# A change to a kernel

A Trainium2 kernel in raw Bass for eight cores. Each change is traced through the code before it is run; then its result is given, and at the end why.

## The inputs

From the reference program:

~~~python
kernel_name = 'mk_decoder_preln_d2_seqx_r4_1bd807'
~~~

The reference program's inputs, by name, type and shape, before any split over the cores:

~~~text
x: float32 [8, 256, 256]
ctx_1024: float32 [8, 77, 256]
mask_1x1xSxS2_fk1: float32 [1, 1, 256, 77]
L0_attn_w_qkv: float32 [768, 256]
L0_attn_b_qkv: float32 [768]
L0_attn_qn_w: float32 [16]
L0_attn_kn_w: float32 [16]
L0_attn_w_proj: float32 [256, 256]
L0_attn_b_proj: float32 [256]
L0_xattn_Wq: float32 [256, 256]
L0_xattn_Wk: float32 [256, 256]
L0_xattn_Wv: float32 [256, 256]
L0_xattn_gq: float32 [16]
L0_xattn_bq: float32 [16]
L0_xattn_gk: float32 [16]
L0_xattn_bk: float32 [16]
L0_xattn_Wo: float32 [256, 256]
L0_xattn_bo: float32 [256]
L0_ffn_centroids: float32 [16, 256]
L0_ffn_expert_biases: float32 [16]
L0_ffn_Wr: float32 [16, 256, 256]
L0_ffn_br: float32 [16, 256]
L0_ffn_Ws: float32 [2, 256, 256]
L0_ffn_bs: float32 [2, 256]
L1_attn_Wq: float32 [256, 256]
L1_attn_bq: float32 [256]
L1_attn_Wk: float32 [256, 256]
L1_attn_bk: float32 [256]
L1_attn_Wv: float32 [256, 256]
L1_attn_bv: float32 [256]
L1_attn_Wo: float32 [256, 256]
L1_attn_bo: float32 [256]
L1_attn_head_mask: float32 [16]
L1_xattn_wq_w: float32 [256, 256]
L1_xattn_wq_b: float32 [256]
L1_xattn_wk_w: float32 [256, 256]
L1_xattn_wk_b: float32 [256]
L1_xattn_wv_w: float32 [256, 256]
L1_xattn_wv_b: float32 [256]
L1_xattn_dense_w: float32 [256, 256]
L1_xattn_dense_b: float32 [256]
L1_ffn_sim_matrix: float32 [256, 8]
L1_ffn_gates: float32 [8]
L1_ffn_q_proj: float32 [8, 256, 128]
L1_ffn_k_proj: float32 [8, 256, 128]
L1_ffn_v_proj: float32 [8, 256, 128]
L1_ffn_o_proj: float32 [8, 128, 256]
~~~

## The kernel

This version passes the check below. Parts that the changes do not touch are left out, as marked.

~~~python
import numpy as np
from contextlib import ExitStack
import concourse.bass as bass
from concourse import mybir
fp32 = mybir.dt.float32
fp32r = mybir.dt.float32r
bf16 = mybir.dt.bfloat16
ALU = mybir.AluOpType
ACT = mybir.ActivationFunctionType
AX = mybir.AxisListType
CORES = 8
S, C = 256, 256
SK = 77
H, DH = 16, 16
P = 128
T = S // P
# ... lines 17 to 22 left out
N_ROUTED, N_ATTN = 16, 8
# ... lines 24 to 33 left out
    engine.nop(nofuse=True)
# ... lines 35 to 41 left out
class Norm:
# ... lines 43 to 69 left out
    def centre_parts(self, dve, bank, t):
        nc, shared = self.nc, self.shared
        nc.vector.scalar_tensor_tensor(shared.xc[:, t], bank[:, 0:C], bank[:, C:C + 1], shared.xc[:, t], ALU.add, ALU.add).then_inc(shared.xc_done, 1)
    def add_x(self, dve, t):
        x = self.shared.x
        self.nc.vector.tensor_tensor(x[:, t, :], self.parts[t][:, 0:C], x[:, t, :], ALU.add).then_inc(self.x_added, 1)
    def wait_added(self, engine, t):
        engine.wait_ge(self.x_added, t + 1)
    def scale(self, pool):
        nc, shared = self.nc, self.shared
        for t in range(T):
            n = self.tiles + t + 1
            pool.wait_ge(shared.moments_done, n)
            nc.gpsimd.tensor_scalar(shared.var_eps[:, t:t + 1], shared.mean_var[:, t, 1:2], LN_EPS, None, ALU.add).then_inc(shared.var_eps_done, 1)
# ... lines 84 to 86 left out
    def scale_quickly(self, act, t):
# ... lines 88 to 91 left out
        nc.scalar.activation(shared.rstd[:, t:t + 1], shared.var_eps[:, t:t + 1], ACT.Exp, scale=-0.5).then_inc(shared.rstd_done, 1)
# ... lines 93 to 97 left out
    def transposed(self, act, bank, t):
        act.wait_ge(self.shared.xc_t_in_psum, self.tiles + t + 1)
        self.nc.scalar.activation(self.shared.xc_t[:, :, tile(t)], bank, ACT.Copy).then_inc(self.shared.xc_t_done, 1)
# ... lines 101 to 116 left out
def maxima_until(n):
    return MAXIMA_ORDER.index(n) + 1
def self_attention(nc, shared, name, norm, following, wqkv, wo, wait_weights, wait_late, wait_values, columns=None, values_bias=None, biases=None,
# ... lines 120 to 122 left out
    with ExitStack() as ctx:
        def sb(n, shape, dt=fp32):
            return ctx.enter_context(nc.sbuf_tensor(f"{name}_{n}", shape, dt))
        def ps(n, shape, dt=fp32):
            return ctx.enter_context(nc.psum_tensor(f"{name}_{n}", shape, dt))
        def signal(n):
            shared.signals.append(nc.alloc_semaphore(f"{name}_{n}"))
            return shared.signals[-1]
# ... lines 131 to 203 left out
        def sync(sp):
            if opening:
                opening.sync(sp)
            if start_others:
                start_others(sp)
        def gpsimd(pool):
            if opening:
                opening.gpsimd(pool)
                norm.scale(pool)
# ... lines 213 to 224 left out
            if not normed:
                wait_values(pool)
                pool.wait_ge(v_copied, 1)
                nc.gpsimd.tensor_tensor(v[:, :, :, 0:DH], v[:, :, :, 0:DH],
                                        values_bias.rearrange("p (h d) -> p h d", d=DH).unsqueeze(1).broadcast_to([P, T, H, DH]), ALU.add).then_inc(v_done, 1)
# ... lines 230 to 232 left out
        def tensor(pe):
# ... lines 234 to 257 left out
            def wait_max_place(n):
                if n in BEFORE_IN_PLACE:
                    pe.wait_ge(max_done, maxima_until(BEFORE_IN_PLACE[n]))
                elif n == 0 and normed:
                    wait_copied(pe)
                elif n <= 1:
                    norm.wait_transposed(pe, T - 1)
                elif n == 4:
                    pe.wait_ge(q_t_done, 1)
                elif n == 5:
# ... lines 268 to 274 left out
            def wait_scores(heads_of):
                for n in heads_of:
# ... lines 277 to 279 left out
                    elif n < 13:
# ... lines 281 to 324 left out
            def weigh(g):
# ... lines 326 to 328 left out
                elif g < G - 1:
# ... lines 330 to 411 left out
        def scalar(act):
# ... lines 413 to 415 left out
            def head_rms(t):
                act.wait_ge(ms_done, t + 1)
                nc.scalar.activation(head_ln[:, t, :], head_ms[:, t, :], ACT.Ln, bias=shared.rms_eps[:, :], scale=1.0 / DH)\
                    .then_inc(ln_ms_done, 1)
                act.wait_ge(ln_ms_done, t + 1)
                nc.scalar.activation(head_rs[:, t, :], head_ln[:, t, :], ACT.Exp, scale=-0.5).then_inc(head_rs_done, 1)
            def copy_q(m):
                if normed:
                    act.wait_ge(q_t_in_psum, CT * (T - 1) + m + 1)
                    nc.scalar.activation(q_t[:, m, :], q_t_bank[m], ACT.Copy).then_inc(q_t_done, 1)
# ... lines 426 to 428 left out
            def copy_keys(e):
                if normed:
                    act.wait_ge(k_t_in_psum, CT * T)
                    act.wait_ge(key_gain_done, 1)
                    nc.scalar.activation(k_t[e][:, 1, :], k_t_bank[1], ACT.Copy, scale=key_gain[:, e:e + 1]).then_inc(k_t_done[1], 1)
                else:
                    act.wait_ge(k_t_in_psum, CT)
                    nc.scalar.activation(k_t[e][:, 1, :], k_t_bank[1], ACT.Identity, bias=columns[:, 1, 1 + e:2 + e],
                                         scale=shared.parity[:, e:e + 1]).then_inc(k_t_done[1], 1)
            def copy_values():
                act.wait_ge(v_in_psum, T)
                act.wait_ge(v_ones_done, 1)
                nc.scalar.activation(v[:, :, :, 0:DH], v_bank[:, :, :].rearrange("p t (h d) -> p t h d", d=DH), ACT.Copy).then_inc(v_copied, 1)
            def copy_max_rows(g):
                act.wait_ge(max_rows_in_psum, g + 1)
                nc.scalar.activation(max_rows[:, g, :], max_rows_bank, ACT.Copy).then_inc(max_rows_done, 1)
            def exponentials(n):
                act.wait_ge(scores_in_psum[n % HG], n // HG + 1)
                nc.scalar.activation(probs[:, n], score_place[n][:, :, :], ACT.Exp, scale=SCALE).then_inc(probs_done, 1)
            def reciprocal(g):
# ... lines 449 to 451 left out
                nc.scalar.activation(den[:, g], log_den[:, g], ACT.Exp, scale=-1.0).then_inc(recip_done, 1)
# ... lines 453 to 500 left out
        def vector(dve):
            def projected(t):
                dve.wait_ge(qk_in_psum, t + 1)
                norm.wait_scaled(dve, t)
                nc.vector.scalar_tensor_tensor(qk[:, t], qk_bank[t][:, :, :], rstd[:, t:t + 1], biases[:, 0:2 * C].rearrange("p (a c) -> p a c", a=2),
                                               ALU.mult, ALU.add).then_inc(qk_done, 1)
            def mean_squares(t):
                dve.wait_ge(sq_done, t + 1)
                nc.vector.tensor_reduce(head_ms[:, t, :], qk_sq[:, t].rearrange("p (h d) -> p h d", d=DH), AX.X, ALU.add)\
# ... lines 510 to 515 left out
            def values(t):
                dve.wait_ge(v_in_psum, T)
                dve.wait_ge(v_ones_done, 1)
                nc.vector.scalar_tensor_tensor(v[:, t, :, 0:DH], v_bank[:, t, :].rearrange("p (h d) -> p h d", d=DH), rstd[:, t:t + 1],
                                               biases[:, 2 * C:3 * C].rearrange("p (h d) -> p h d", d=DH), ALU.mult, ALU.add).then_inc(v_done, 1)
            def copy_keys(e):
# ... lines 522 to 525 left out
                else:
                    dve.wait_ge(k_t_in_psum, 1)
                    nc.vector.tensor_scalar(k_t[e][:, 0, :], k_t_bank[0], shared.parity[:, e:e + 1], columns[:, 0, 1 + e:2 + e],
                                            ALU.mult, ALU.add).then_inc(k_t_done[0], 1)
# ... lines 530 to 603 left out
def negative_means(nc, dve, wo, sums, sums_done, means_done):
    nc.vector.tensor_reduce(sums[:, :], wo[:, :, 0:C], AX.X, ALU.add).then_inc(sums_done, 1)
    dve.wait_ge(sums_done, 1)
    nc.vector.tensor_scalar(wo[:, :, C], sums[:, :], -1.0 / C, None, ALU.mult).then_inc(means_done, 1)
def finish_layer(nc, dve, x, out_bank, out_in_psum, x_done, following):
# ... lines 609 to 613 left out
    for t in range(T):
        dve.wait_ge(out_in_psum, t + 1)
        nc.vector.tensor_tensor(x[:, t, :], out_bank[t][:, 0:C], x[:, t, :], ALU.add).then_inc(x_done, 1)
# ... lines 617 to 620 left out
class NormedContextKeys:
    def __init__(self, nc, shared, name, wkv, wq, wait, wait_wq, gain, offset):
        self.wait, self.wait_wq = wait, wait_wq
# ... lines 624 to 633 left out
    def copy(self, act, bank):
        act.wait_ge(self.in_psum, 1)
        self.nc.scalar.activation(self.shared.ctx_kv[0:SK, :], bank[0:SK, :], ACT.Copy).then_inc(self.copied, 1)
    def prepare(self, pool):
# ... lines 638 to 649 left out
        def sum_heads(out, src, n):
            halves = shared.ctx_halves[0:n, 0:src.shape[1], :]
            half = DH // 2
            step(ops.tensor_tensor(halves, src[:, :, 0:half], src[:, :, half:DH], ALU.add))
            while half > 2:
                half //= 2
                step(ops.tensor_tensor(halves[:, :, 0:half], halves[:, :, 0:half], halves[:, :, half:2 * half], ALU.add))
            step(ops.tensor_tensor(out, halves[:, :, 0], halves[:, :, 1], ALU.add))
# ... lines 658 to 667 left out
        step(ops.tensor_scalar(sums, sums, 1.0 / DH, LN_EPS, ALU.mult, ALU.add))
# ... lines 669 to 682 left out
    def copy_keys(self, act, bank):
        act.wait_ge(self.k_t_in_psum, 1)
        for e in range(2):
            self.nc.scalar.activation(self.k_t[:, e, :, :], bank, ACT.Identity, bias=self.offset[:, e:e + 1], scale=self.gain[:, e:e + 1])\
# ... lines 687 to 691 left out
class ContextKeys:
    def __init__(self, nc, shared, name, wkv, wait, columns, values_bias):
        self.nc, self.shared, self.wkv, self.wait, self.columns, self.values_bias = nc, shared, wkv, wait, columns, values_bias
# ... lines 695 to 708 left out
    def copy(self, dve, bank):
        dve.wait_ge(self.in_psum, 1)
        for m in range(CT):
            for e in range(2):
                self.nc.vector.tensor_scalar(self.k_t[:, e, m, :], bank[:, m * SK:(m + 1) * SK], self.shared.parity[:, e:e + 1],
                                             self.columns[:, m, 1 + e:2 + e], ALU.mult, ALU.add).then_inc(self.copied, 1)
# ... lines 715 to 718 left out
def cross_attention(nc, shared, name, norm, following, keys, wq, wo, wait_late, columns, mask=None, at_start=None, at_end=None, w_split=None, router=None, attention_weights=None,
# ... lines 720 to 723 left out
    with ExitStack() as ctx:
        def sb(n, shape, dt=fp32):
            return ctx.enter_context(nc.sbuf_tensor(f"{name}_{n}", shape, dt))
        def ps(n, shape, dt=fp32):
            return ctx.enter_context(nc.psum_tensor(f"{name}_{n}", shape, dt))
        def signal(n):
            shared.signals.append(nc.alloc_semaphore(f"{name}_{n}"))
            return shared.signals[-1]
# ... lines 732 to 793 left out
        def shift(engine, g):
            flat = "p t h s -> p (t h) s"
            return engine.tensor_tensor(shifted[:, g].rearrange(flat), masked_scores[:, g].rearrange(flat),
                                        neg_max[:, g].rearrange("p t h -> p (t h)").unsqueeze(2).broadcast_to([P, T * HG, SK]), ALU.add)
        def sync(sp):
            pass
        def gpsimd(pool):
# ... lines 801 to 811 left out
            else:
                norm.scale(pool)
# ... lines 814 to 945 left out
        def scalar(act):
            def square(t):
                act.wait_ge(q_in_psum, t + 1)
                norm.wait_scaled(act, t)
                nc.scalar.activation(q_sq[:, t, :], q_bank[t][:, 0:C], ACT.Square, scale=rstd[:, t:t + 1]).then_inc(sq_done, 1)
            def head_norm(t):
                act.wait_ge(ss_done, t + 1)
                nc.scalar.activation(head_ln[:, t, :], head_ss[:, t, :], ACT.Ln, bias=shared.ln_eps[:, :], scale=1.0 / DH).then_inc(ln_done, 1)
                act.wait_ge(ln_done, t + 1)
                nc.scalar.activation(head_rs[:, t, :], head_ln[:, t, :], ACT.Exp, scale=-0.5).then_inc(head_rs_done, 1)
# ... lines 956 to 958 left out
            def sigmoids(g):
                act.wait_ge(scores_in_psum[g], 1)
                nc.scalar.activation(probs[:, heads(g), :], key_scores[g], ACT.Sigmoid, scale=SCALE).then_inc(probs_done, 1)
# ... lines 962 to 964 left out
            def reciprocals(n, first, last):
# ... lines 966 to 968 left out
                nc.scalar.activation(den[:, first:last], log_den[:, first:last], ACT.Exp, scale=-1.0).then_inc(recip_done, 1)
# ... lines 970 to 985 left out
            else:
# ... lines 987 to 998 left out
                nc.scalar.activation(q_t[:, 1, :], q_t_bank[1], ACT.Identity, scale=columns[:, 0:1], bias=columns[:, 1:2]).then_inc(q_t_done[1], 1)
# ... lines 1000 to 1003 left out
        def vector(dve):
            def sum_squares(t):
                dve.wait_ge(sq_done, t + 1)
                nc.vector.tensor_reduce(head_ss[:, t, :], q_sq[:, t].rearrange("p (h d) -> p h d", d=DH), AX.X, ALU.add).then_inc(ss_done, 1)
# ... lines 1008 to 1012 left out
            def copy_q(m):
                if masked:
                    dve.wait_ge(q_in_psum, m + 1)
                    nc.vector.tensor_scalar(q_t[:, m, :], q_t_bank[m], columns[:, m, 0:1], None, ALU.add).then_inc(q_t_done[m], 1)
                else:
                    dve.wait_ge(q_t_in_psum, CT * (T - 1) + m + 1)
                    nc.vector.tensor_scalar(q_t[:, m, :], q_t_bank[m], columns[:, 0:1], columns[:, 1:2], ALU.mult, ALU.add).then_inc(q_t_done[m], 1)
            def mask_scores(g, t):
                dve.wait_ge(scores_in_psum[g], t + 1)
                nc.vector.scalar_tensor_tensor(masked_scores[:, g, t], token_scores[g][:, t], SCALE,
                                               mask[:, t, :].unsqueeze(1).broadcast_to([P, HG, SK]), ALU.mult, ALU.add).then_inc(masked_done, 1)
# ... lines 1024 to 1033 left out
            def copy_attn(g):
                dve.wait_ge(attn_in_psum, g + 1)
                nc.vector.tensor_scalar(attn[:, g], attn_bank[g], shared.bias_row, None, ALU.add).then_inc(attn_done, 1)
# ... lines 1037 to 1076 left out
class ExpertWeights:
    def __init__(self, nc, weights, high, low, wait):
        self.nc, self.weights, self.high, self.low, self.wait = nc, weights, high, low, wait
        self.high_done = nc.alloc_semaphore("f0_w_high_done")
        self.low_done = nc.alloc_semaphore("f0_w_low_done")
    def round_high(self, act, pair):
        self.nc.scalar.activation(self.high[pair], self.weights[pair], ACT.Copy).then_inc(self.high_done, 1)
# ... lines 1084 to 1087 left out
def shared_and_routed_experts(nc, shared, name, norm, following, wait_weights, wait_shared, w_split, centroids, bias, ws, wb, at_end):
    x = shared.x
    PAIRS = N_ROUTED // 2
    USES = PAIRS * T
    order = [(pair, t) for pair in range(PAIRS - 2) for t in range(T)] + [(pair, t) for t in range(T) for pair in (PAIRS - 2, PAIRS - 1)]
    added_until = {use: max([n for n in range(use) if order[n][1] == order[use][1]], default=-1) + 1 for use in range(USES)}
    with ExitStack() as ctx:
        def sb(n, shape, dt=fp32):
            return ctx.enter_context(nc.sbuf_tensor(f"{name}_{n}", shape, dt))
        def ps(n, shape, dt=fp32):
            return ctx.enter_context(nc.psum_tensor(f"{name}_{n}", shape, dt))
        def signal(n):
            shared.signals.append(nc.alloc_semaphore(f"{name}_{n}"))
            return shared.signals[-1]
# ... lines 1102 to 1105 left out
        for pair in range(EARLY_PAIRS, PAIRS):
# ... lines 1107 to 1120 left out
        acc = sb("acc", [P, T, C])
# ... lines 1122 to 1148 left out
        first_added = signal("first_added")
        pair_added = signal("pair_added")
        def sync(sp):
            pass
        def gpsimd(pool):
# ... lines 1154 to 1159 left out
            norm.scale(pool)
# ... lines 1161 to 1165 left out
            for pair in range(EARLY_PAIRS, PAIRS):
                w_split.take_low(pool, pair)
            at_end(pool)
        def tensor(pe):
# ... lines 1170 to 1193 left out
            def experts(n):
# ... lines 1195 to 1202 left out
                if n == USES - 1:
                    pe.wait_ge(pair_added, n - BANKS + 2)
                    for one in range(2):
                        for k, (u_part, w_part) in enumerate(products):
# ... lines 1207 to 1211 left out
                for k, (u_part, w_part) in enumerate(products):
# ... lines 1213 to 1233 left out
        def scalar(act):
            for t in range(T):
                norm.transposed(act, u_t_bank[t], t)
            for t in range(T):
                nc.scalar.activation(u_high[:, :, tile(t)], u_t_bank[t], ACT.Copy).then_inc(u_high_done, 1)
# ... lines 1239 to 1243 left out
            for pair in range(EARLY_PAIRS + 1, PAIRS):
                w_split.round_high(act, pair)
            act.wait_ge(gates_t_in_psum, 1)
            nc.scalar.activation(gates_t[:, :], gates_bank[:, :], ACT.Copy).then_inc(gates_t_done, 1)
            for t in range(T):
                following.scale_quickly(act, t)
        def vector(dve):
# ... lines 1251 to 1254 left out
            def route():
                dve.wait_ge(logits_in_psum, 1)
                for t in range(T):
                    norm.wait_scaled(dve, t)
                    nc.vector.scalar_tensor_tensor(logits[:, t, :], logits_bank[:, t, :], rstd[:, t:t + 1], bias[:, :], ALU.mult, ALU.add)\
# ... lines 1260 to 1285 left out
            def add_u(t):
                nc.vector.scalar_tensor_tensor(acc[:, t, :], xc[:, t, :], rstd[:, t:t + 1], x[:, t, :], ALU.mult, ALU.add).then_inc(shared_added, 1)
            def add_shared(t):
                dve.wait_ge(shared_in_psum, 1)
                dve.wait_ge(pair_added, ADDED_AT - T + t + 1)
                nc.vector.scalar_tensor_tensor(acc[:, t, :], shared_bank[:, t, :], rstd[:, t:t + 1], acc[:, t, :], ALU.mult, ALU.add)\
                    .then_inc(shared_added, 1)
            def add_biases(t):
                dve.wait_ge(biases_in_psum, 1)
                dve.wait_ge(shared_added, T + t + 1)
                nc.vector.tensor_tensor(acc[:, t, :], bias_bank[:, t, :], acc[:, t, :], ALU.add).then_inc(shared_added, 1)
            def add_experts(n):
                pair, t = order[n]
                e = 2 * pair
                for k in range(2):
                    dve.wait_ge(expert_in_psum, n + 1 + (k if n == USES - 1 else 0))
                    if k == 1:
                        dve.wait_ge(first_added, n + 1)
                    elif n < T:
                        dve.wait_ge(shared_added, t + 1)
                        dve.wait_ge(scaled_gates_done, T)
                    elif ADDED_AT <= n < ADDED_AT + T:
# ... lines 1308 to 1310 left out
                    dst = x[:, t, :] if pair == PAIRS - 1 and k == 1 else acc[:, t, :]
                    product = last_bank[k] if n == USES - 1 else expert_bank[n % BANKS][:, k * C:(k + 1) * C]
                    nc.vector.scalar_tensor_tensor(dst, product, scaled_gates[:, t, e + k:e + k + 1],
                                                   acc[:, t, :], ALU.mult, ALU.add).then_inc((first_added, pair_added)[k], 1)
# ... lines 1315 to 1324 left out
            for n in range(USES):
# ... lines 1326 to 1331 left out
                if order[n][0] == PAIRS - 1:
# ... lines 1333 to 1342 left out
class AttentionWeights:
    def __init__(self, nc, weights, high, low, wait):
        self.nc, self.weights, self.high, self.low, self.wait = nc, weights, high, low, wait
# ... lines 1346 to 1352 left out
    def round_by_scalar(self, act, i):
        if i == BY_VECTOR:
            self.wait(act)
        self.nc.scalar.activation(self.high[:, :, i], self.weights[:, :, i], ACT.Copy).then_inc(self.high_by_scalar, 1)
# ... lines 1357 to 1369 left out
class Router:
    def __init__(self, nc, shared, sim, gate, wait, wait_ones):
        self.nc, self.shared, self.sim, self.gate, self.wait, self.wait_ones = nc, shared, sim, gate, wait, wait_ones
        self.sq_done, self.in_psum, self.floor_done, self.norm_done, self.sim_done, self.gate_done = (
            nc.alloc_semaphore(f"router_{n}") for n in ("sq_done", "in_psum", "floor_done", "norm_done", "sim_done", "gate_done"))
    def square(self, act):
        self.wait(act)
        self.nc.scalar.activation(self.shared.sim_sq[:, :, :], self.sim[:, :, :], ACT.Square).then_inc(self.sq_done, 1)
        self.nc.scalar.activation(self.gate[:, :], self.gate[:, :], ACT.Exp, scale=-1.0).then_inc(self.gate_done, 1)
# ... lines 1379 to 1384 left out
    def floor(self, dve):
# ... lines 1386 to 1388 left out
        self.nc.vector.tensor_scalar(self.gate[:, :], self.gate[:, :], 1.0, None, ALU.add).then_inc(self.gate_done, 1)
# ... lines 1390 to 1399 left out
        pool.wait_ge(self.sim_done, 1)
def attention_of_experts(nc, shared, name, norm, router, w_split, wo, causal, store, wait_weights, wait_constants):
    x = shared.x
    sim, gate = router.sim, router.gate
    with ExitStack() as ctx:
        def sb(n, shape, dt=fp32):
            return ctx.enter_context(nc.sbuf_tensor(f"{name}_{n}", shape, dt))
        def ps(n, shape, dt=fp32):
            return ctx.enter_context(nc.psum_tensor(f"{name}_{n}", shape, dt))
        def signal(n):
            shared.signals.append(nc.alloc_semaphore(f"{name}_{n}"))
            return shared.signals[-1]
        xc, u_t, rstd = norm.xc, norm.xc_t, norm.rstd
        u_high = sb("u_high", [P, CT, S], fp32r)
        u_low = sb("u_low", [P, CT, S], fp32r)
        var_rstd = sb("var_rstd", [P, T])
        norm_sq = sb("norm_sq", [P, T])
        norm_sq_eps = sb("norm_sq_eps", [P, T])
        norm_recip = sb("norm_recip", [P, T])
        logit_scale = sb("logit_scale", [P, T])
        scaled_experts = sb("scaled_experts", [P, T, N_ATTN])
        logits = sb("logits", [P, T, N_ATTN + 7])
        fallback = sb("fallback", [P, T, 1])
        top = sb("top", [P, T, 8])
        best_two = sb("best_two", [P, T, 8])
        others = sb("others", [P, T, N_ATTN + 7])
        experts = sb("experts", [P, T, N_ATTN])
        gated = sb("gated", [P, T, N_ATTN])
        absent = sb("absent", [P, T, N_ATTN])
        gated_used = sb("gated_used", [P, T, N_ATTN])
        masked_logits = sb("masked_logits", [P, T, N_ATTN])
        neg_top = sb("neg_top", [P, T])
        route_exps = sb("route_exps", [P, T, N_ATTN])
        route_total = sb("route_total", [P, T])
        route_recip = sb("route_recip", [P, T])
        weights = sb("weights", [P, T, N_ATTN])
        out_weights = sb("out_weights", [P, T, N_ATTN])
        qkv = sb("qkv", [P, T, 3, P])
        qk_t = sb("qk_t", [P, 2, S])
        scores = sb("scores", [P, 3, P])
        neg_max = sb("neg_max", [P, T])
        exps = sb("exps", [P, 3, P])
        total = sb("total", [P, T])
        recip = sb("recip", [P, T])
# ... lines 1444 to 1449 stand in the diff
        scores_bank = ps("scores_bank", [P, 4, P])
        attn_bank = ps("attn_bank", [P, 2, S])
        logits_bank = route_bank[:, 0, 0:T * N_ATTN].rearrange("p (t e) -> p t e", t=T)
        in_front = [ring[0][:, :], ring[1][:, :], qk_t_bank[:, :, :].rearrange("p a s -> p (a s)"), scores_bank[:, :, :].rearrange("p a k -> p (a k)"),
                    attn_bank[:, :, :].rearrange("p a s -> p (a s)"), ring[2][:, :], ring[3][:, :]]
        used_again = {IN_FRONT: 0, IN_FRONT + 1: 1, IN_FRONT + 2: 5, IN_FRONT + 3: 6}
        def bank_of(use):
            return in_front[use] if use < IN_FRONT else ring[(use - IN_FRONT) % RING][:, :]
        def wait_bank(pe, use):
            if use >= IN_FRONT:
                pe.wait_ge(ring_used, used_again.get(use, use - RING) + 1)
        u_t_bank = [ring[RING - T + t][:, 0:C].rearrange("p (c s) -> p c s", c=CT) for t in range(T)]
        exps_t_bank = route_bank[:, 0:3, :]
        constants_done = signal("constants_done")
        u_high_done = signal("u_high_done")
        u_low_done = signal("u_low_done")
        var_rstd_done = signal("var_rstd_done")
        norm_sq_done = signal("norm_sq_done")
        norm_eps_done = signal("norm_eps_done")
        norm_done = signal("norm_done")
        logit_scale_done = signal("logit_scale_done")
        scaled_experts_done = signal("scaled_experts_done")
        logits_in_psum = signal("logits_in_psum")
        logits_done = signal("logits_done")
        top_done = signal("top_done")
        best_two_done = signal("best_two_done")
        others_done = signal("others_done")
        fallback_done = signal("fallback_done")
        experts_done = signal("experts_done")
        gated_done = signal("gated_done")
        absent_done = signal("absent_done")
        gated_used_done = signal("gated_used_done")
        masked_logits_done = signal("masked_logits_done")
        neg_top_done = signal("neg_top_done")
        route_exps_done = signal("route_exps_done")
        route_recip_done = signal("route_recip_done")
        weights_done = signal("weights_done")
        ring_filled = signal("ring_filled")
        ring_used = signal("ring_used")
        qk_t_in_psum = signal("qk_t_in_psum")
        qk_t_done = signal("qk_t_done")
        scores_in_psum = signal("scores_in_psum")
        scores_done = signal("scores_done")
        max_done = signal("max_done")
        exps_done = signal("exps_done")
        exps_t_in_psum = signal("exps_t_in_psum")
        exps_t_done = signal("exps_t_done")
        attn_in_psum = signal("attn_in_psum")
        attn_done = signal("attn_done")
        recip_done = signal("recip_done")
        out_weights_done = signal("out_weights_done")
# ... lines 1501 to 1511 stand in the diff
                sp.wait_ge(ring_used, OUTPUT_USE[t, PAIRS - 1] + 1)
                store(sp, t)
        def gpsimd(pool):
            def token_norms():
                norm.wait_scaled(pool, T - 1)
                nc.gpsimd.tensor_tensor(var_rstd[:, :], shared.mean_var[:, :, 1], rstd[:, :], ALU.mult).then_inc(var_rstd_done, 1)
                pool.wait_ge(var_rstd_done, 1)
                nc.gpsimd.tensor_tensor(norm_sq[:, :], var_rstd[:, :], rstd[:, :], ALU.mult).then_inc(norm_sq_done, 1)
                pool.wait_ge(norm_sq_done, 1)
                nc.gpsimd.tensor_scalar(norm_sq_eps[:, :], norm_sq[:, :], float(C), NORM_EPS ** 2, ALU.mult, ALU.max).then_inc(norm_eps_done, 1)
                pool.wait_ge(norm_eps_done, 1)
                nc.gpsimd.tensor_tensor(norm_recip[:, :], norm_sq_eps[:, :], shared.neg_half[:, 0:T], ALU.pow).then_inc(norm_done, 1)
                pool.wait_ge(norm_done, 1)
                nc.gpsimd.tensor_tensor(logit_scale[:, :], norm_recip[:, :], rstd[:, :], ALU.mult).then_inc(logit_scale_done, 1)
            norm.scale(pool)
            token_norms()
# ... lines 1528 to 1533 stand in the diff
                pe.wait_ge(router.sim_done, 1)
                for t in range(T):
                    for c in range(CT):
                        last = nc.tensor.matmul(logits_bank[:, t, :], u_t[:, c, tile(t)], sim[:, c, :], start=(c == 0), stop=(c == CT - 1))
                last.then_inc(logits_in_psum, 1)
            def project(t, i):
                use = t * N_ATTN + i
                bank = bank_of(use)[:, 0:3 * P]
                wait_bank(pe, use)
                if use >= IN_FRONT - T:
                    norm.wait_transposed(pe, T - 1)
                    pe.wait_ge(u_low_done, T)
                if use == 3:
                    norm.wait_added(pe, T - 1)
                pe.wait_ge(u_high_done, t + 1)
                w_split.wait_parts(pe, i)
                products = ((u_high, w_split.high), (u_low, w_split.high), (u_high, w_split.low))
                for k, (u_part, w_part) in enumerate(products):
                    if k == 1:
                        pe.wait_ge(u_low_done, t + 1)
                    for c in range(CT):
                        last = nc.tensor.matmul(bank, u_part[:, c, tile(t)], w_part[:, c, i, :, :].rearrange("p n d -> p (n d)"),
                                                start=(k == 0 and c == 0), stop=(k == len(products) - 1 and c == CT - 1))
                last.then_inc(ring_filled, 1)
            def project_group(kind, group):
                use = USE_OF[kind, group]
                wait_bank(pe, use)
                products = ((u_high, w_split.high), (u_low, w_split.high), (u_high, w_split.low))
                for k, (u_part, w_part) in enumerate(products):
                    for c in range(CT):
                        if kind == "qk":
                            moving = w_part[:, c, 2 * group:2 * group + 2, 0:2, :].rearrange("p e n d -> p e (n d)")
                        else:
                            moving = w_part[:, c, 4 * group:4 * group + 4, 2, :]
                        last = nc.tensor.matmul(bank_of(use), u_part[:, c, tile(1)], moving,
                                                start=(k == 0 and c == 0), stop=(k == len(products) - 1 and c == CT - 1))
                last.then_inc(ring_filled, 1)
            def transpose_qk(t):
                pe.wait_ge(ring_used, N_ATTN if t == 0 else USE_OF["qk", QK_GROUPS - 1] + 1)
                if t == 1:
                    pe.wait_ge(qk_t_done, 1)
                for which in range(2):
                    last = nc.tensor.transpose(qk_t_bank[:, which, tile(t)], qkv[:, t, which, :], shared.ident[:, :])
                last.then_inc(qk_t_in_psum, 1)
            def attend(t):
# ... lines 1579 to 1593 left out
            def weigh(t):
                pe.wait_ge(exps_t_done, t + 1)
                if t == 1:
                    pe.wait_ge(attn_done, 1)
                    pe.wait_ge(ring_used, USE_OF["v", V_GROUPS - 1] + 1)
# ... lines 1599 to 1602 left out
            def output(t, pair):
                use = OUTPUT_USE[t, pair]
                pe.wait_ge(attn_done, t + 1)
                wait_bank(pe, use)
                nc.tensor.matmul(bank_of(use), attn_t[:, tile(t)], wo[:, 2 * pair:2 * pair + 2, :].rearrange("p a c -> p (a c)"),
                                 start=True, stop=True).then_inc(ring_filled, 1)
# ... lines 1609 to 1615 left out
                    route()
            project_group("qk", 0)
            transpose_qk(0)
            project_group("qk", 1)
            attend(0)
            project_group("qk", 2)
            transpose_exps(0)
            project_group("v", 0)
            weigh(0)
            project_group("qk", 3)
            output(0, 0)
            transpose_qk(1)
            project_group("v", 1)
            attend(1)
            output(0, 1)
            output(0, 2)
            transpose_exps(1)
            output(0, 3)
            weigh(1)
            for pair in range(PAIRS):
                output(1, pair)
        def scalar(act):
            def round_u(t):
                nc.scalar.activation(u_high[:, :, tile(t)], u_t_bank[t], ACT.Copy).then_inc(u_high_done, 1)
            def exponentials_of_routes():
                act.wait_ge(neg_top_done, 1)
                for t in range(T):
                    nc.scalar.activation(route_exps[:, t, :], masked_logits[:, t, :], ACT.Exp, bias=neg_top[:, t:t + 1],
                                         accum_out=route_total[:, t:t + 1]).then_inc(route_exps_done, 1)
            def copy_qk_t(t):
                act.wait_ge(qk_t_in_psum, t + 1)
                nc.scalar.activation(qk_t[:, :, tile(t)], qk_t_bank[:, :, tile(t)], ACT.Copy).then_inc(qk_t_done, 1)
            def exponentials(t):
                act.wait_ge(max_done, t + 1)
                nc.scalar.activation(exps[:, TILES_OF[t], :], scores[:, TILES_OF[t], :], ACT.Exp, bias=neg_max[:, t:t + 1],
                                     accum_out=total[:, t:t + 1]).then_inc(exps_done, 1)
            def copy_exps_t(t):
                act.wait_ge(exps_t_in_psum, t + 1)
                nc.scalar.activation(exps_t[:, TILES_OF[t], :], exps_t_bank[:, TILES_OF[t], :], ACT.Copy).then_inc(exps_t_done, 1)
            def copy_attn(t):
                act.wait_ge(attn_in_psum, t + 1)
                nc.scalar.activation(attn_t[:, tile(t)], attn_bank[:, 0, tile(t)], ACT.Copy).then_inc(attn_done, 1)
            norm.transposed(act, u_t_bank[0], 0)
            round_u(0)
# ... lines 1660 to 1670 stand in the diff
                nc.vector.tensor_tensor(u_low[:, :, tile(t)], u_t_bank[t], u_high[:, :, tile(t)].bitcast(fp32), ALU.subtract).then_inc(u_low_done, 1)
            def choose():
                dve.wait_ge(logits_in_psum, 1)
                dve.wait_ge(router.gate_done, 3)
                dve.wait_ge(logit_scale_done, 1)
                for t in range(T):
                    nc.vector.scalar_tensor_tensor(logits[:, t, 0:N_ATTN], logits_bank[:, t, :], logit_scale[:, t:t + 1],
                                                   gate[:, :], ALU.mult, ALU.subtract).then_inc(logits_done, 1)
                dve.wait_ge(logits_done, T)
                dve.wait_ge(constants_done, 2)
                for t in range(T):
                    nc.vector.max(top[:, t, :], logits[:, t, :]).then_inc(top_done, 1)
                dve.wait_ge(top_done, T)
                nc.vector.tensor_scalar(fallback[:, :, :], top[:, :, 0:1], 0.0, 8.0, ALU.is_le, ALU.mult).then_inc(fallback_done, 1)
                nc.vector.tensor_copy(best_two[:, :, 0:1], top[:, :, 0:1]).then_inc(best_two_done, 1)
                dve.wait_ge(fallback_done, 1)
                nc.vector.scalar_tensor_tensor(best_two[:, :, 1:2], fallback[:, :, :], -4.0, top[:, :, 1:2], ALU.add, ALU.min).then_inc(best_two_done, 1)
                dve.wait_ge(best_two_done, 2)
                wait_apart(dve)
                for t in range(T):
                    nc.vector.match_replace(others[:, t, :], best_two[:, t, :], logits[:, t, :], 4.0).then_inc(others_done, 1)
                for t in range(T):
                    dve.wait_ge(others_done, t + 1)
                    nc.vector.tensor_scalar(scaled_experts[:, t, :], others[:, t, 0:N_ATTN], 0.0, rstd[:, t:t + 1], ALU.is_gt, ALU.mult)\
                        .then_inc(scaled_experts_done, 1)
                dve.wait_ge(scaled_experts_done, T)
            def route_logits():
                nc.vector.tensor_scalar(experts[:, :, :], others[:, :, 0:N_ATTN], 0.0, None, ALU.is_gt).then_inc(experts_done, 1)
                nc.vector.tensor_scalar(gated[:, :, :], logits[:, :, 0:N_ATTN], 0.0, None, ALU.max).then_inc(gated_done, 1)
                dve.wait_ge(experts_done, 1)
                nc.vector.tensor_scalar(absent[:, :, :], experts[:, :, :], 1.0, 1e9, ALU.subtract, ALU.mult).then_inc(absent_done, 1)
                dve.wait_ge(gated_done, 1)
                nc.vector.tensor_tensor(gated_used[:, :, :], gated[:, :, :], experts[:, :, :], ALU.mult).then_inc(gated_used_done, 1)
                dve.wait_ge(absent_done, 1)
                dve.wait_ge(gated_used_done, 1)
                nc.vector.tensor_tensor(masked_logits[:, :, :], absent[:, :, :], gated_used[:, :, :], ALU.add).then_inc(masked_logits_done, 1)
                dve.wait_ge(masked_logits_done, 1)
                nc.vector.tensor_reduce(neg_top[:, :], masked_logits[:, :, :], AX.X, ALU.max, negate=True).then_inc(neg_top_done, 1)
            def route_weights():
                dve.wait_ge(route_exps_done, T)
                nc.vector.reciprocal(route_recip[:, :], route_total[:, :]).then_inc(route_recip_done, 1)
                dve.wait_ge(route_recip_done, 1)
                for t in range(T):
                    nc.vector.scalar_tensor_tensor(weights[:, t, :], route_exps[:, t, :], route_recip[:, t:t + 1], experts[:, t, :],
                                                   ALU.mult, ALU.mult).then_inc(weights_done, 1)
            def add_projected(t, i):
                use = t * N_ATTN + i
                dve.wait_ge(ring_filled, use + 1)
                expert = scaled_experts[:, t, i:i + 1]
                total_t = qkv[:, t].rearrange("p a d -> p (a d)")
                if i == 0:
                    nc.vector.tensor_scalar(total_t, bank_of(use)[:, 0:3 * P], expert, None, ALU.mult).then_inc(ring_used, 1)
                else:
                    dve.wait_ge(ring_used, use)
                    nc.vector.scalar_tensor_tensor(total_t, bank_of(use)[:, 0:3 * P], expert, total_t, ALU.mult, ALU.add)\
                        .then_inc(ring_used, 1)
            def add_group(kind, group):
                use = USE_OF[kind, group]
                size, per = (2, 2 * P) if kind == "qk" else (4, P)
                dve.wait_ge(ring_filled, use + 1)
                total_1 = qkv[:, 1, 0:2, :].rearrange("p a d -> p (a d)") if kind == "qk" else qkv[:, 1, 2, :]
                added = qk_added if kind == "qk" else v_added
                for k in range(size):
                    i = size * group + k
                    expert = scaled_experts[:, 1, i:i + 1]
                    bank = bank_of(use)[:, k * per:(k + 1) * per]
                    signal_of = ring_used if k == size - 1 else added
                    if i == 0:
                        nc.vector.tensor_scalar(total_1, bank, expert, None, ALU.mult).then_inc(signal_of, 1)
                    else:
                        if k == 0:
                            dve.wait_ge(ring_used, USE_OF[kind, group - 1] + 1)
                        else:
                            dve.wait_ge(added, (size - 1) * group + k)
                        nc.vector.scalar_tensor_tensor(total_1, bank, expert, total_1, ALU.mult, ALU.add).then_inc(signal_of, 1)
            def maximum(t):
                tiles = TILES_OF[t]
                dve.wait_ge(scores_in_psum, t + 1)
                wait_constants(dve)
                nc.vector.scalar_tensor_tensor(scores[:, tiles, :], scores_bank[:, tiles, :], P ** -0.5, causal[:, tiles, :], ALU.mult, ALU.add)\
                    .then_inc(scores_done, 1)
                dve.wait_ge(scores_done, t + 1)
                nc.vector.tensor_reduce(neg_max[:, t:t + 1], scores[:, tiles, :], AX.XY, ALU.max, negate=True).then_inc(max_done, 1)
            def weights_of_outputs(t):
                dve.wait_ge(exps_done, t + 1)
                nc.vector.reciprocal(recip[:, t:t + 1], total[:, t:t + 1]).then_inc(recip_done, 1)
                dve.wait_ge(recip_done, t + 1)
                dve.wait_ge(weights_done, T)
                nc.vector.tensor_scalar(out_weights[:, t, :], weights[:, t, :], recip[:, t:t + 1], None, ALU.mult).then_inc(out_weights_done, 1)
                dve.wait_ge(out_weights_done, t + 1)
            def add_output(t, pair):
                use = OUTPUT_USE[t, pair]
                bank = bank_of(use).rearrange("p (a c) -> p a c", a=2)
# ... lines 1764 to 1776 stand in the diff
            for t in range(T):
                norm.add_x(dve, t)
            norm.wait_added(dve, T - 1)
            choose()
            for i in range(N_ATTN):
                add_projected(0, i)
            route_logits()
            add_group("qk", 0)
            maximum(0)
            add_group("qk", 1)
            route_weights()
            add_group("qk", 2)
            weights_of_outputs(0)
            add_group("v", 0)
            add_group("qk", 3)
            add_output(0, 0)
            add_group("v", 1)
            maximum(1)
            add_output(0, 1)
# ... lines 1796 to 1803 stand in the diff
        def sb(n, shape, dt=fp32):
            return ctx.enter_context(nc.sbuf_tensor(n, shape, dt))
        class Shared:
            pass
        shared = Shared()
        shared.signals = []
        shared.x = sb("x_res", [P, T, C])
        shared.sim_sq = sb("sim_sq", [P, CT, N_ATTN])
        shared.sim_norm = sb("sim_norm", [P, N_ATTN])
        shared.stats = sb("stats", [P, T, 6])
        shared.mean_var = sb("mean_var", [P, T, 2])
        shared.var_eps = sb("var_eps", [P, T])
        shared.rstd = sb("rstd", [P, T])
        shared.xc = sb("xc", [P, T, C])
        shared.xc_t = sb("xc_t", [P, CT, S])
        shared.ident = sb("ident", [P, P])
        shared.ident_bf = sb("ident_bf", [P, P], bf16)
        shared.ones = sb("ones", [P, P])
        shared.neg_half = sb("neg_half", [P, T * H])
        shared.rms_eps = sb("rms_eps", [P, 1])
        shared.ln_eps = sb("ln_eps", [P, 1])
        shared.bias_row = shared.ident[:, DH:DH + 1]
        shared.ctx_t = sb("ctx_t", [P, CT, SK])
        shared.ctx_kv = sb("ctx_kv", [P, 2 * C])
        shared.ctx_work = sb("ctx_work", [P, C])
        shared.ctx_halves = sb("ctx_halves", [P, CT * H, DH // 2])
        shared.ctx_sums = sb("ctx_sums", [P, H])
        shared.wq_sums = sb("wq_sums", [P, CT * H])
        shared.ctx_k_t = sb("ctx_k_t", [P, 2, CT, SK])
        shared.ctx_v = sb("ctx_v", [SK, H, 2 * DH])
        shared.next_ctx_k_t = sb("next_ctx_k_t", [P, 2, CT, SK])
        shared.next_ctx_v = sb("next_ctx_v", [SK, H, 2 * DH])
        shared.selector = sb("selector", [P, P], bf16)
        warm = sb("warm", [P, S], bf16)
        columns = sb("columns", [P, COLUMNS])
        shared.parity = columns[:, 0:2]
        of_a1, of_x1 = (columns[:, 11 + n * 3 * CT:11 + (n + 1) * 3 * CT].rearrange("p (m n) -> p m n", m=CT) for n in range(2))
        experts = sb("experts", [P, CT * (N_ROUTED + 1) * C])
        f0 = dict(centroids=sb("f0_centroids", [P, CT, N_ROUTED]), bias=sb("f0_bias", [P, N_ROUTED]), wb=sb("f0_wb", [N_ROUTED + 2, C]),
                  wr=experts[:, 0:CT * N_ROUTED * C].rearrange("p (a e c) -> p a e c", a=CT, e=N_ROUTED),
                  ws=experts[:, CT * N_ROUTED * C:].rearrange("p (a c) -> p a c", a=CT))
        a1 = dict(wqkv=sb("a1_wqkv", [P, CT, 3 * C]), wo=sb("a1_wo", [P, G, C]), columns=of_a1, values_bias=sb("a1_values_bias", [P, C])[:, :])
        head_mask = sb("a1_head_mask", [P, G])
        x1 = dict(wq=sb("x1_wq", [P, CT, C]), wkv=sb("x1_wkv", [P, CT, 2 * C]), wo=sb("x1_wo", [P, G, C + 1]),
                  mask=sb("x1_mask", [P, T, SK]))
# ... lines 1849 to 1916 left out
        def start_loads(sp, *layers):
            for layer in layers:
                for dst, src in loads[layer]:
                    sp.dma_start(dst, src).then_inc(loaded[layer], 16)
# ... lines 1921 to 1926 left out
        class Opening:
            @staticmethod
            def sync(sp):
                start_loads(sp, "first")
                sp.wait_ge(row_cleared, 1)
                start_loads(sp, "row", "a0_values", "ctx", "columns", "x0", "a0_late", "x0_late", "next_keys", "f0", "rest")
# ... lines 1933 to 1978 left out
            def copy_row(act, banks, n):
                part = SPREAD[n]
                act.wait_ge(row_in_psum, n + 1)
                nc.scalar.activation(biases[:, part], banks[n][:, 0:part.stop - part.start], ACT.Copy).then_inc(row_done, 1)
        def prepare_shared_weights(pool):
            wait_loaded("f0")(pool)
            nc.gpsimd.tensor_tensor(f0["ws"], ws_pair[:, :, 0, :], ws_pair[:, :, 1, :], ALU.add).then_inc(shared_weights_done, 1)
            pool.wait_ge(shared_weights_done, 1)
            nc.gpsimd.tensor_scalar(f0["ws"], f0["ws"], 0.5, None, ALU.mult).then_inc(shared_weights_done, 1)
        def prepare_later_layers(pool):
            nc.gpsimd.memset(f1["causal"][:, :, :], 0.0).then_inc(causal_done, 1)
            for n, diagonal in enumerate((0, 2)):
# ... lines 1991 to 2000 left out
        def store(sp, t):
            sp.dma_start(out.rearrange(by_tile, p=P)[:, t, :], shared.x[:, t, :]).then_inc(stored, 16)
# ... lines 2003 to 2018 left out
        def run(layers, closing=None):
            with nc.Block() as block:
                @block.sync
                def _(sp):
                    for layer in layers:
                        layer.sync(sp)
                    if closing:
                        closing(sp)
# ... lines 2027 to 2042 left out
        def wait_all(sp):
            sp.wait_ge(stored, 16 * T)
            for layer in loads:
                wait_loaded(layer)(sp)
# ... lines 2047 to 2079 left out
        run([
            self_attention(nc, shared, "a1", norms[3], norms[4], start_others=lambda sp: start_loads(sp, "f1"), w_split=attention_weights, next_means=x1_means,
# ... lines 2082 to 2162 left out
~~~

## The check

Each version is built for the chip and then run in the instruction-level simulator with its race detector on. The run must end, and the outputs must be finite and agree with the reference within bounds. A version can fail by a data race, a semaphore race, a deadlock, NaN or inf, wrong values, a read of memory that it has not written, or a refusal by the build. The simulator fills memory that was never written with NaN and refuses most reads of bytes that still belong to an earlier tile. The race detector takes semaphore waits and drains, with what follows from them, as order. Queue order serves between TensorE's matmuls and transposes, except in the row-tile case below; on another engine it does not order a compute instruction's write after an earlier compute instruction's read, whatever the distance. It also counts as data races, when nothing orders them, two engines on one PSUM bank and 32-partition quadrant, reads included; two matmuls from different row tiles of one tiling mode into one bank and quadrant; and two Pool instructions in which different Q7 cores both read or both write the same 16 partitions, the cores being counted from each operand's start partition. A wait on an engine's compute instruction covers its earlier compute instructions. Most reads of SBUF or PSUM bytes last written under another tensor's name are refused, padding included.

## Change 1, to the kernel above

~~~diff
--- before.py
+++ after.py
@@ -1444,6 +1444,8 @@
         exps_t = sb("exps_t", [P, 3, P])
         attn_t = sb("attn_t", [P, S])
         acc = sb("acc", [P, T, C])
+        by_act = sb("by_act", [P, 2, C])
+        by_act_sum = sb("by_act_sum", [P, C])
         ring = [ps(f"ring{n}", [P, 4 * P]) for n in range(RING)]
         qk_t_bank = ps("qk_t_bank", [P, 2, S])
         route_bank = ps("route_bank", [P, 4, P])
@@ -1501,11 +1503,15 @@
         first_added = signal("first_added")
         qk_added = signal("qk_added")
         v_added = signal("v_added")
+        by_act_done = signal("by_act_done")
+        by_act_summed = signal("by_act_summed")
         PAIRS = N_ATTN // 2
         QK_GROUPS, V_GROUPS = N_ATTN // 2, N_ATTN // 4
         USE_OF = {("qk", 0): N_ATTN, ("qk", 1): N_ATTN + 1, ("qk", 2): N_ATTN + 2, ("v", 0): N_ATTN + 3, ("qk", 3): N_ATTN + 4, ("v", 1): N_ATTN + 5}
         PROJECTED = N_ATTN + QK_GROUPS + V_GROUPS
         USE_OF["v", 1] = PROJECTED
+        BY_ACT = (1, 2)
+        LAST_FIRST = PAIRS - len(BY_ACT) + 1
         OUTPUT_USE = {(n // PAIRS, n % PAIRS): PROJECTED + n if n else PROJECTED - 1 for n in range(T * PAIRS)}
         def sync(sp):
             for t in range(T):
@@ -1528,6 +1534,8 @@
             nc.gpsimd.memset(logits[:, :, N_ATTN:], -4.0).then_inc(constants_done, 1)
             pool.wait_ge(constants_done, 1)
             nc.gpsimd.memset(best_two[:, :, 2:8], -4.0).then_inc(constants_done, 1)
+            pool.wait_ge(by_act_done, len(BY_ACT))
+            nc.gpsimd.tensor_tensor(by_act_sum[:, :], by_act[:, 0, :], by_act[:, 1, :], ALU.add).then_inc(by_act_summed, 1)
         def tensor(pe):
             def route():
                 norm.wait_transposed(pe, T - 1)
@@ -1660,11 +1668,19 @@
             norm.transposed(act, u_t_bank[1], 1)
             round_u(1)
             exponentials_of_routes()
+            def scale_outputs():
+                act.wait_ge(out_weights_done, T)
+                for n, pair in enumerate(BY_ACT):
+                    use = OUTPUT_USE[1, pair]
+                    act.wait_ge(ring_filled, use + 1)
+                    nc.scalar.activation(by_act[:, n, :], bank_of(use)[:, C:2 * C], ACT.Copy, scale=out_weights[:, 1, 2 * pair + 1:2 * pair + 2])\
+                        .then_inc(by_act_done, 1)
             for t in range(T):
                 copy_qk_t(t)
                 exponentials(t)
                 copy_exps_t(t)
                 copy_attn(t)
+            scale_outputs()
         def vector(dve):
             def take_u_low(t):
                 dve.wait_ge(u_high_done, t + 1)
@@ -1764,13 +1780,24 @@
                 dve.wait_ge(ring_filled, use + 1)
                 for k in range(2):
                     if k == 1:
-                        dve.wait_ge(first_added, t * PAIRS + pair + 1)
+                        dve.wait_ge(first_added, t * PAIRS + (LAST_FIRST if t == 1 and pair == PAIRS - 1 else pair + 1))
+                    elif t == 1 and pair == PAIRS - 1:
+                        dve.wait_ge(first_added, PAIRS + LAST_FIRST - 1)
                     elif pair >= 1:
                         dve.wait_ge(ring_used, OUTPUT_USE[t, pair - 1] + 1)
                     src = x[:, t, :] if pair == 0 and k == 0 else acc[:, t, :]
                     dst = x[:, t, :] if pair == PAIRS - 1 and k == 1 else acc[:, t, :]
                     nc.vector.scalar_tensor_tensor(dst, bank[:, k, :], out_weights[:, t, 2 * pair + k:2 * pair + k + 1], src, ALU.mult, ALU.add)\
                         .then_inc((first_added, ring_used)[k], 1)
+            def add_output_shared(pair):
+                use = OUTPUT_USE[1, pair]
+                if pair not in BY_ACT:
+                    add_output(1, pair)
+                    return
+                dve.wait_ge(ring_filled, use + 1)
+                dve.wait_ge(ring_used, OUTPUT_USE[1, pair - 1] + 1)
+                nc.vector.scalar_tensor_tensor(acc[:, 1, :], bank_of(use)[:, 0:C], out_weights[:, 1, 2 * pair:2 * pair + 1], acc[:, 1, :],
+                                               ALU.mult, ALU.add).then_inc(ring_used, 1)
             for t in range(T):
                 norm.moments(dve, t)
                 take_u_low(t)
@@ -1796,8 +1823,12 @@
             add_output(0, 2)
             add_output(0, 3)
             weights_of_outputs(1)
-            for pair in range(PAIRS):
-                add_output(1, pair)
+            for pair in range(PAIRS - 1):
+                add_output_shared(pair)
+            dve.wait_ge(by_act_summed, 1)
+            dve.wait_ge(ring_used, OUTPUT_USE[1, PAIRS - 2] + 1)
+            nc.vector.tensor_tensor(acc[:, 1, :], by_act_sum[:, :], acc[:, 1, :], ALU.add).then_inc(first_added, 1)
+            add_output(1, PAIRS - 1)
         return Layer(sync, gpsimd, tensor, scalar, vector)
 def decoder(nc, w, out):
     with ExitStack() as ctx:
~~~

### Trace

1. Hunks, in order:
   - New SBUF tensors `by_act` [128, 2, 256] (2 KiB per partition) and `by_act_sum` [128, 256] (1 KiB).
   - New semaphores `by_act_done`, `by_act_summed`; constants `BY_ACT = (1, 2)` and `LAST_FIRST`.
   - Pool: at its end, a wait on `by_act_done` and a sum into `by_act_sum`.
   - Scalar: `scale_outputs` reads the upper half of two ring banks, after the `for t` loop.
   - Vector: `add_output` waits altered for t=1, pair 3; new `add_output_shared`; closing sequence rewritten with one extra add.

2. Indices. `PAIRS` = 4, `QK_GROUPS` = 4, `V_GROUPS` = 2, so `PROJECTED` = 8+4+2 = 14 and `USE_OF["v", 1]` = 14. `OUTPUT_USE`: (0,0) = 13, (0,1..3) = 15..17, (1,0..3) = 18..21. `LAST_FIRST` = 4-2+1 = 3. `in_front` has seven entries ending in `ring[2]`, `ring[3]`, and `used_again` is keyed for four uses after it. With seven in front and four in the ring, uses 18..21 sit in `ring[3]`, `ring[0]`, `ring[1]`, `ring[2]`. The values of `IN_FRONT` and `RING` stand in left-out lines, but these entries agree with 7 and 4, and nothing below rests on the exact ring index.

3. Can the `first_added` counts stall Vector? t=0 gives four increments. (1,0) is not in `BY_ACT`, so `add_output(1, 0)` runs: its k=0 makes 5 and its k=1 waits `1 * 4 + 1` = 5. Pairs 1 and 2 increment only `ring_used`. The extra add makes 6. `add_output(1, 3)`, k=0, waits `PAIRS + LAST_FIRST - 1` = 6 and makes 7; k=1 waits `4 + 3` = 7. All are met exactly.

4. Does `ring_used` still count one per use? Pair 1 waits `OUTPUT_USE[1, 0] + 1` = 19 and makes 20; pair 2 waits 20 and makes 21; the extra add waits `OUTPUT_USE[1, 2] + 1` = 21; pair 3 makes 22. The store waits `OUTPUT_USE[1, 3] + 1` = 22. Every increment comes from Vector, so no foreign increment can meet a wait.

5. Is there a cycle between the engines? Scalar reaches `scale_outputs` after `copy_attn(1)`, which needs the tensor queue through `weigh(1)`. `out_weights_done` reaches 2 in `weights_of_outputs(1)`, which Vector runs before any t=1 output. `ring_filled` for uses 19 and 20 comes from `output(1, 1)` and `output(1, 2)`, whose bank waits concern earlier uses that Vector releases without needing Scalar's new work. Scalar then makes `by_act_done` 2, Pool sums, and Vector passes `by_act_summed`. The chain runs one way.

6. Operand legality. Scalar's Copy with a [128, 1] scale has a counterpart in `copy_keys`, `ACT.Copy, scale=key_gain[:, e:e + 1]`, and the Trainium skill's page on the scalar engine allows per-partition scale operands. Pool's add touches only SBUF, all 128 partitions from the same start, so each core keeps its own rows. `by_act` is fully written, n=0 and n=1, before `pool.wait_ge(by_act_done, len(BY_ACT))` passes; `by_act_sum` is read after `dve.wait_ge(by_act_summed, 1)`. Those bytes are written before they are read.

7. Is the arithmetic whole? For t=1 the k=0 halves of pairs 1 and 2 go through Vector, and weights `2 * pair + 1` = 3 and 5 go through Scalar from columns `C:2 * C`, the same columns as `bank[:, 1, :]`. The sum is added to `acc` before pair 3 writes `x`. Only the order of the additions changes.

8. Is the matmul output's bank shared by the two new readers? Each ring tensor is `ps(f"ring{n}", [P, 4 * P])`: 512 fp32, 2048 bytes per partition, exactly one PSUM bank. `output` fills it whole with one matmul of two 256-column halves. Vector reads `bank_of(use)[:, 0:C]` and Scalar reads `bank_of(use)[:, C:2 * C]`. The columns are disjoint, but the bank and all four 32-partition quadrants are the same. The Trainium skill's PSUM page states that a ScalarE read together with a VectorE read of one bank and quadrant raises the collision, disjoint columns included, and the check names reads among two-engine bank conflicts.

9. Are these two reads ordered, then? For use 19, Vector waits `ring_filled` 20 and `ring_used` 19. The first comes from TensorE, the second from Vector itself. Scalar waits `out_weights_done` 2, set by Vector before any t=1 output, and `ring_filled` 20. Neither wait covers the other engine's read of use 19: Vector first waits on Scalar's work at `by_act_summed`, after both its reads, and Scalar never waits on `ring_used`. Use 20 is alike: Vector waits `ring_used` 20 and `ring_filled` 21; Scalar waits `ring_filled` 21 only. The last matmul of each use releases both engines at once. No drain or other wait appears between them, so the pairs on uses 19 and 20 are unordered on every schedule.

10. Other bank users. TensorE writes use 21 after `ring_used` reaches about 18, in a different ring bank from 19 and 20, and no use beyond 21 exists in this layer, so no refill lands under Scalar's late read. The conflict of step 9 stands by itself.

11. Space grows by 3 KiB per partition. The total cannot be formed from the printed lines, and it stays a small uncertainty.

12. Weighing. Counts, values, first writes and progress all close. The finding is that Scalar's upper-half read and Vector's lower-half read of one ring bank, at uses 19 and 20, have no wait between them. That should be reported as a PSUM bank conflict before any output is compared. A build refusal over space is the only earlier possibility and nothing printed points to it.

Verdict before the run: it fails with a data race (chance of passing: 4 in 100).

### Result

The version failed with a data race.

~~~text
PsumBankConflict: PSUM bank conflict (core 0): DVE READ(f1_ring0) and the earlier Activation READ(f1_ring0) both use PSUM bank 0, partitions 0-31, and nothing orders them: the earlier instruction is Activation instruction #150 and engine DVE is only synchronized with Activation instructions through #149.
Prior Instruction I-2307 : ACT Activation wait:S[f1_ring_filled]>=20 out=[dt.float32@f1_by_act_set:[[512, 128], [1, 256]]] in=[dt.float32@f1_ring0_set+256:[[512, 128], [1, 256]], 0, dt.float32@f1_out_weights_set+11:[[16, 128], [1, 1]], 0] func=ActivationFunctionType.Copy  update:S[f1_by_act_done]++1
Current Instruction I-2642 : DVE TensorScalarPtr wait:S[f1_ring_used]>=19 out=[dt.float32@f1_acc_set+256:[[512, 128], [1, 256]]] in=[dt.float32@f1_ring0_set:[[512, 128], [1, 256]], dt.float32@f1_out_weights_set+10:[[16, 128], [1, 1]], dt.float32@f1_acc_set+256:[[512, 128], [1, 256]]] op0=AluOpType.mult reverse0=False op1=AluOpType.add reverse1=False apply_transpose=False is_tensor_scalar_addr=False is_scalar_tensor_tensor=True is_tensor_tensor_scan=False negate_second_output=False  update:S[f1_ring_used]++1
~~~

## Trying a fix

Step 9 found this fault. Activation #150 is `scale_outputs` on use 19, waiting `ring_filled` 20; DVE's `ring_used>=19` read is `add_output_shared(1)`, both on `f1_ring0`. Use 20 repeats it. Scalar must wait for Vector's read of each use, which `ring_used` at `use + 1` signals.

~~~diff
--- before.py
+++ after.py
@@ -1673,5 +1673,5 @@
                 for n, pair in enumerate(BY_ACT):
                     use = OUTPUT_USE[1, pair]
-                    act.wait_ge(ring_filled, use + 1)
+                    act.wait_ge(ring_used, use + 1)
                     nc.scalar.activation(by_act[:, n, :], bank_of(use)[:, C:2 * C], ACT.Copy, scale=out_weights[:, 1, 2 * pair + 1:2 * pair + 2])\
                         .then_inc(by_act_done, 1)
~~~

Vector raises `ring_used` to 20 and 21 on reading uses 19 and 20, after its own `ring_filled` waits, so the new wait covers the matmuls too. Vector waits for Scalar's products only at `by_act_summed`, after both increments, so no cycle forms. The later increment to 22 follows that wait. No count or tensor is added; a fault hidden behind the first, likely in left-out lines, is the remaining risk. Chance of passing: 92 in 100.

The patched version passed the check.

The pass confirms the wait on `ring_used` at `use + 1` as a cure for uses 19 and 20 together, though not on a chip, where the patched version was not run. It gives up the overlap of Scalar's read with Vector's in one bank; Scalar still does both products. "Scalar must wait for Vector's read" is too strong: either order would do, such as Vector waiting for `by_act_done`.

## Why change 1 failed

Two engines on one PSUM bank and 32-partition quadrant need an order, reads included; the check states it, and the PSUM page agrees. Before the change Vector alone read the results of `output`. A chip can be harmed: that page measured ScalarE-read against VectorE-read as raising `PSUM_COLLISION`, with mostly wrong data, when the streams overlap. This kernel's overlap on a chip was not run.

The trace in hindsight. The verdict was right. Steps 8 and 9 decided it and hold in that: one bank, disjoint columns, no wait between the reads. Step 9 has one false phrase, "Vector first waits on Scalar's work at `by_act_summed`": `weights_of_outputs` already has `dve.wait_ge(exps_done, t + 1)`. It holds only for the reads in `scale_outputs`. "releases both engines at once" is also too strong, since Vector additionally waits on `ring_used` there.

Steps 2 and 10 leaned on left-out `IN_FRONT` and `RING`; the message confirms `f1_ring0` for use 19. Step 2's "nothing below rests on the exact ring index" is too strong, since step 10 takes from it that use 21 is in a different bank from uses 19 and 20. That the simulator ran the kernel shows that the build accepted it, which closes the space doubt of step 11. No message named the use 20 pair; the patched version orders it as well, and counts and progress held there.

To carry over. When work on a matmul result is split between Scalar and Vector, check that each PSUM bank and quadrant is used, for reads or writes, by one engine at a time. Disjoint columns do not separate two reads, and a shared wait on the producer does not order them.
